# A change to a kernel

A Trainium2 kernel in Tile for eight cores. Each change is traced through the code before it is run; then its result is given, and at the end why.

## The inputs

From the reference program:

~~~python
kernel_name = 'mk_seq_postln_d1_jaxref_r4_906d6c'
~~~

The reference program's inputs, by name, type and shape, before any split over the cores:

~~~text
L0_attn_x: bfloat16 [8, 512, 256]
L0_attn_W_in: bfloat16 [256, 768]
L0_attn_b_in: bfloat16 [768]
L0_attn_short_w: bfloat16 [768, 3]
L0_attn_short_b: bfloat16 [768]
L0_attn_W1: bfloat16 [3, 64]
L0_attn_b1: bfloat16 [64]
L0_attn_f1: bfloat16 [64]
L0_attn_W2: bfloat16 [64, 64]
L0_attn_b2: bfloat16 [64]
L0_attn_f2: bfloat16 [64]
L0_attn_W3: bfloat16 [64, 256]
L0_attn_b3: bfloat16 [256]
L0_attn_filter_bias: bfloat16 [256]
L0_attn_W_out: bfloat16 [256, 256]
L0_attn_b_out: bfloat16 [256]
L0_ffn_gate_w: bfloat16 [16, 256]
L0_ffn_w1: bfloat16 [16, 128, 256]
L0_ffn_w3: bfloat16 [16, 128, 256]
L0_ffn_w2: bfloat16 [16, 256, 128]
L0_ffn_sw1: bfloat16 [128, 256]
L0_ffn_sw3: bfloat16 [128, 256]
L0_ffn_sw2: bfloat16 [256, 128]
~~~

## The kernel

This version passes the check below.

~~~python
import math
import ml_dtypes
import numpy as np
from concourse import mybir, bass
from concourse.libnrt import PhysicalAddress, get_dma_mask_from_physical, logical_to_physical_core_id
A = mybir.ActivationFunctionType
OP = mybir.AluOpType
F32, BF, F16, F32R = mybir.dt.float32, mybir.dt.bfloat16, mybir.dt.float16, mybir.dt.float32r
L, D, H = 512, 256, 128
RND = 12582912.0
TWO_PI = 6.283185
def input_shard_spec():
    s = ("core_a", "core_b", "hbm")
    return {
        "L0_attn_x": (s, None, None),
        "L0_ffn_w1": (s, None, None),
        "L0_ffn_w3": (s, None, None),
        "L0_ffn_w2": (s, None, None),
    }
def _consts():
    k = np.arange(256) + 0.5
    ang = 2 * np.pi * np.outer(np.arange(512), k) / 512
    f = np.concatenate([np.cos(ang), -np.sin(ang)], 1)
    part = lambda a: np.ascontiguousarray(a.reshape(-1, 128, a.shape[1]).transpose(1, 0, 2))
    fa = part(f[:256]).astype(np.float16)
    fb = part(-f[256:]).astype(np.float16)
    inv = part(f[:256].T).astype(np.float16)
    t = np.arange(L, dtype=np.float64) / (L - 1)
    i = np.arange(L, dtype=np.float64)
    ph = 1e-4 * 2 * np.pi * i / L
    pe = np.stack([t, np.cos(ph), -np.sin(ph), np.ones(L)])[:, ::-1] / (2 * np.pi)
    delta = np.abs(np.linspace(math.log(0.01) / 0.3, math.log(0.01) / 1.5, D))
    dec = np.exp(-t[:, None] * delta) * 2.0 ** (4 * (np.arange(L)[:, None] // 128))
    dec = part(dec).astype(np.float16)
    dout = part(np.exp(-delta[:, None] * (1 - t[None, :])) * 16.0).astype(np.float32)
    return dict(
        fa=fa, fb=fb, inv=inv, dec=dec, dout=dout,
        pe=np.ascontiguousarray(pe).astype(np.float32),
        i16=np.eye(128).astype(np.float16),
        ibf=np.eye(128).astype(ml_dtypes.bfloat16),
    )
def kernel(tc, ins, outs):
    nc = tc.nc
    V, S, G, T = nc.vector, nc.scalar, nc.gpsimd, nc.tensor
    I = {k.replace("L0_", ""): v for k, v in ins.items()}
    C = {k: nc.inline_tensor(v, name="c_" + k) for k, v in _consts().items()}
    with tc.tile_pool(name="sb", bufs=1) as sb, \
            tc.tile_pool(name="wk", bufs=3) as wk, \
            tc.tile_pool(name="dr", bufs=1, space=bass.MemoryType.DRAM) as dr, \
            tc.tile_pool(name="ps", bufs=1, space=bass.MemoryType.PSUM) as ps:
        def bank(dt=F32, tag="u", bufs=4):
            return ps.tile([128, 512 if dt in (F32, F32R) else 1024], dt, name="b_" + tag, tag=tag, bufs=bufs)
        fbank = lambda dt=F32: bank(dt, "f", 2)
        mbank = lambda dt=F32: bank(dt, "m", 2)
        mm = lambda out, l, r, st, sp: T.matmul(out, lhsT=l, rhs=r, start=st, stop=sp)
        p3 = lambda ap, n: ap.rearrange("p (a b) -> p a b", a=n)
        def load(eng, name, shape, src, dt=BF, dst=None):
            t_ = sb.tile(shape, dt, name=name)
            eng.dma_start(out=t_[:] if dst is None else dst(t_), in_=src)
            return t_
        def cload(eng, key, shape, dt):
            return load(eng, "k_" + key, shape, C[key][:], dt)
        junk = sb.tile([128, 512], BF, name="junk")
        V.memset(junk[:], 0.0)
        xn = load(nc.sync, "xn", [128, 4, 256], I["attn_x"][0].rearrange("(n p) d -> p n d", p=128))
        ibf = cload(nc.scalar, "ibf", [128, 128], BF)
        pe = sb.tile([128, 512], F32, name="pe")
        V.memset(pe[:], 0.0)
        w1f = sb.tile([128, 64], F32, name="w1f")
        V.memset(w1f[:], 0.0)
        f1b = load(nc.sync, "f1b", [4, 64], I["attn_f1"][:].unsqueeze(0).broadcast_to([4, 64]))
        w1a = load(nc.scalar, "w1a", [4, 64], I["attn_W1"][:], dst=lambda t_: t_[0:3, :])
        G.dma_start(out=w1a[3:4, :], in_=I["attn_b1"][:].unsqueeze(0))
        nc.sync.dma_start(out=pe[0:4, :], in_=C["pe"][:])
        wn = sb.tile([128, 2, 768], BF, name="wn")
        nc.scalar.dma_start(out=wn[:], in_=I["attn_W_in"][:].rearrange("(n p) w -> p n w", p=128))
        prm = sb.tile([6, 640], BF, name="prm")
        nc.sync.dma_start(out=prm[:, 0:384], in_=I["attn_short_w"][:].rearrange("(c p) k -> c (p k)", c=6))
        nc.scalar.dma_start(out=prm[:, 384:512], in_=I["attn_b_in"][:].rearrange("(c p) -> c p", c=6))
        G.dma_start(out=prm[:, 512:640], in_=I["attn_short_b"][:].rearrange("(c p) -> c p", c=6))
        w2a = load(nc.sync, "w2a", [65, 64], I["attn_W2"][:], dst=lambda t_: t_[0:64, :])
        G.dma_start(out=w2a[64:65, :], in_=I["attn_b2"][:].unsqueeze(0))
        sbz = sb.tile([128, 512], BF, name="sbz")
        V.memset(sbz[:], 0.0)
        G.dma_start(out=sbz[0:1, :], in_=I["attn_short_b"][256:768].unsqueeze(0))
        prm2 = sb.tile([2, 256], BF, name="prm2")
        G.dma_start(out=prm2[:, 0:128], in_=I["attn_filter_bias"][:].rearrange("(n p) -> n p", n=2))
        G.dma_start(out=prm2[:, 128:256], in_=I["attn_b_out"][:].rearrange("(n p) -> n p", n=2))
        warm = sb.tile([128, 2], F32, name="warm")
        V.memset(warm[:], 0.0)
        S.activation(warm[:, 1:2], warm[:, 0:1], A.Silu)
        f2b = load(nc.scalar, "f2b", [65, 64], I["attn_f2"][:].unsqueeze(0).broadcast_to([65, 64]))
        dec = cload(nc.sync, "dec", [128, 4, 256], F16)
        i16 = cload(nc.sync, "i16", [128, 128], F16)
        fa = cload(nc.scalar, "fa", [128, 2, 512], F16)
        e1 = load(nc.sync, "e1", [128, 2, 256], I["ffn_w1"][:].rearrange("e h d -> h e d"))
        e3 = load(nc.sync, "e3", [128, 2, 256], I["ffn_w3"][:].rearrange("e h d -> h e d"))
        e2 = load(nc.sync, "e2", [128, 2, 2, 128], I["ffn_w2"][:].rearrange("e (n p) h -> p e n h", p=128))
        w3a = load(G, "w3a", [65, 256], I["attn_W3"][:], F16, dst=lambda t_: t_[0:64, :])
        G.dma_start(out=w3a[64:65, :], in_=I["attn_b3"][:].unsqueeze(0))
        inv = cload(nc.sync, "inv", [128, 4, 256], F16)
        wo_b = load(nc.sync, "wo_b", [128, 2, 256], I["attn_W_out"][:].rearrange("(n p) w -> p n w", p=128))
        dout = cload(nc.sync, "dout", [128, 2, 512], F32)
        fb = cload(nc.sync, "fb", [128, 2, 512], F16)
        gw = load(nc.sync, "gw", [16, 256], I["ffn_gate_w"][:])
        s1 = load(nc.sync, "s1", [128, 256], I["ffn_sw1"][:])
        s3 = load(nc.sync, "s3", [128, 256], I["ffn_sw3"][:])
        s2 = load(nc.sync, "s2", [128, 2, 128], I["ffn_sw2"][:].rearrange("(n p) h -> p n h", p=128))
        ones = sb.tile([128, 128], BF, name="ones")
        V.memset(ones[:], 1.0)
        negh = sb.tile([128, 2], F32, name="negh")
        V.memset(negh[:], -0.5)
        epst = sb.tile([128, 1], F32, name="epst")
        V.memset(epst[:], 1e-5)
        rnd = sb.tile([128, 1], F32, name="rnd")
        V.memset(rnd[:], RND)
        xT = sb.tile([128, 2, 512], F16, name="xT")
        h1a = sb.tile([65, 512], F32, name="h1a")
        V.memset(h1a[64:65, :], 1.0)
        uT = sb.tile([128, 6, 514], F16, name="uT")
        V.memset(uT[:, :, 0:2], 0.0)
        xTb = sb.tile([128, 2, 512], F16, name="xTb")
        h2 = sb.tile([128, 4, 65], F16, name="h2")
        V.memset(h2[:, :, 64:65], 1.0)
        land = sb.tile([128, 8, 4, 256], BF, name="land")
        V.memset(land[:, :, 0, :], 0.0)
        V.tensor_tensor(w1f[0:4, :], w1a[:], f1b[:], OP.mult)
        G.memset(land[:, :, 2, :], 0.0)
        G.memset(land[:, :, 3, :], 0.0)
        def xpose(kc, copy):
            b = mbank(BF)
            for n in range(4):
                T.transpose(b[:, n * 128:n * 128 + 128], xn[:, n, kc * 128:kc * 128 + 128], ibf[:])
            copy(xT[:, kc, :], b[:, 0:512])
        par = sb.tile([128, 34], F32, name="par")
        parh = sb.tile([128, 18], F16, name="parh")
        dg = sb.tile([128, 6, 3, 128], F16, name="dg")
        def params():
            b = mbank(BF)
            for j in range(5):
                src = prm[:, j:384:3] if j < 3 else prm[:, 128 * j:128 * j + 128]
                T.transpose(b[:, 6 * j:6 * j + 6], src, ibf[0:6, 0:6])
            V.tensor_copy(parh[:], b[:, 0:18])
            V.tensor_copy(par[:, 0:30], b[:, 0:30])
        def params2_mm():
            b = fbank(BF)
            for j in range(2):
                T.transpose(b[:, 2 * j:2 * j + 2], prm2[:, 128 * j:128 * j + 128], ibf[0:2, 0:2])
            return b
        P_ = lambda j, c: par[:, 6 * j + c:6 * j + c + 1]
        fbias = par[:, 30:32]
        def diag(c0, eng):
            w = parh[:].rearrange("p (k c) -> p c k", k=3)[:, c0:c0 + 2, :]
            for c in range(2):
                eng.tensor_tensor(dg[:, c0 + c], ibf[:].unsqueeze(1).broadcast_to([128, 3, 128]),
                                  w[:, c, :].unsqueeze(2).broadcast_to([128, 3, 128]), OP.mult)
        def in_mm(c):
            b = bank()
            for kc in range(2):
                mm(b[:], wn[:, kc, 128 * c:128 * c + 128], xT[:, kc, :], kc == 0, kc == 1)
            return b
        def in_ev(c, b, eng):
            if eng is S:
                S.activation(uT[:, c, 2:514], b[:], A.Identity, bias=P_(3, c))
            else:
                V.tensor_scalar(uT[:, c, 2:514], b[:], P_(3, c), None, OP.add)
        red = {}
        def turns_tmp(key, src, np_, w):
            red[key] = wk.tile([np_, w], F32, name="tmp", tag="tmp")
            S.activation(red[key][:], src, A.Identity, bias=rnd[0:np_, :])
        def turns_sub(key, src, np_, w):
            n_ = sb.tile([np_, w], F32, name=key)
            V.scalar_tensor_tensor(n_[:], red[key][:], -RND, src, OP.add, OP.subtract)
            return n_
        w2f = sb.tile([65, 64], F32, name="w2f")
        K = [sb.tile([128, 1024], F16, name=f"K{i}") for i in range(2)]
        fh = [sb.tile([65, 512], F16, name=f"fh{i}") for i in range(2)]
        def keep_warm(b, n):
            for _ in range(n):
                mm(b[:], junk[:, 0:128], junk[:], True, True)
        def filt2_mm():
            b = fbank()
            for n in range(4):
                mm(b[:, 64 * n:64 * n + 64], h1a[:, 128 * n:128 * n + 128], w2f[:], True, True)
            return b
        def fh_mm(blk):
            b = fbank()
            if blk == 0:
                lst = [(0, fa, 0), (1, fa, 1)]
            else:
                lst = [(2, fa, 0), (3, fa, 1), (0, fb, 0), (1, fb, 1)]
            for j, (hc, f, c) in enumerate(lst):
                mm(b[0:65, :], h2[:, hc, :], f[:, c, :], j == 0, j == len(lst) - 1)
            return b
        def k_mm(blk, half):
            b = bank() if blk else fbank()
            for j in range(2):
                c = half * 2 + j
                mm(b[:, 256 * j:256 * j + 256], fh[blk][:, 128 * c:128 * c + 128], w3a[:], True, True)
            return b
        def k_evac(blk, half, b, eng):
            dst = K[blk][:, 512 * half:512 * half + 512]
            if eng is S:
                S.activation(dst, b[:], A.Copy, scale=2.0 ** -6)
            else:
                V.tensor_scalar(dst, b[:], 2.0 ** -6, None, OP.mult)
        vm = sb.tile([128, 4, 256], F16, name="vm")
        def conv_mm(n, part=None, b=None):
            if part != 1:
                b = bank()
                mm(b[:], ones[:], sbz[:], True, False)
            for c in (range(4) if part is None else (0, 1) if part == 0 else (2, 3)):
                for k in range(3):
                    mm(b[:, 128 * c:128 * c + 128], uT[:, 2 + c, 128 * n + k:128 * n + k + 128], dg[:, 2 + c, k, :], False, (c, k) == (3, 2))
            return b
        x1d = [sb.tile([128, 256], F16, name=f"x1d{n}") for n in range(4)]
        def conv_x1(n, b):
            V.tensor_tensor(x1d[n][:], b[:, 0:256], dec[:, n, :], OP.mult)
        def conv_vm(n, b):
            V.scalar_tensor_tensor(vm[:, n, :], b[:, 256:512], 2.0 ** (-4 - 4 * n), x1d[n][:], OP.mult, OP.mult)
        Vf = [sb.tile([128, 1024], F16, name=f"V{i}") for i in range(2)]
        def v_mm(blk, half):
            b = bank()
            for j in range(2):
                c = half * 2 + j
                for tcn in range(2):
                    mm(b[:, 256 * j:256 * j + 256], fa[:, tcn, 128 * c:128 * c + 128], vm[:, 2 * blk + tcn, :], tcn == 0, tcn == 1)
            return b
        def v_ev(blk, half, b):
            S.activation(Vf[blk][:, 512 * half:512 * half + 512], b[:], A.Copy, scale=0.25)
        x0 = sb.tile([128, 2, 512], F32R, name="x0")
        dx0 = sb.tile([128, 2, 512], F32, name="dx0")
        def x0_tap(c, k, eng):
            t_ = wk.tile([128, 512], F16, name=f"xt{k}")
            if eng is S:
                S.activation(t_[:], uT[:, c, k:k + 512], A.Identity, scale=P_(k, c))
                return t_
            eng.tensor_scalar(t_[:], uT[:, c, k:k + 512], P_(k, c), P_(4, c) if k == 2 else 0.0, OP.mult, OP.add)
            return t_
        def x0_add(ts, eng):
            eng.tensor_tensor(ts[0][:], ts[0][:], ts[1][:], OP.add)
        def x0_fin(c, blk, ts):
            tb = slice(256 * blk, 256 * blk + 256)
            G.tensor_tensor(x0[:, c, tb], ts[0][:, tb], ts[2][:, tb], OP.add)
        def x0_dec(c, blk):
            tb = slice(256 * blk, 256 * blk + 256)
            G.tensor_tensor(dx0[:, c, tb], x0[:, c, tb], dout[:, c, tb], OP.mult)
        def tr_mm(a1, a3, a2, b=None):
            b = mbank(BF) if b is None else b
            for n in range(2):
                T.transpose(b[:, 128 * n:128 * n + 128], a1(n), ibf[:])
                T.transpose(b[:, 256 + 128 * n:384 + 128 * n], a3(n), ibf[:])
                T.transpose(b[:, 512 + 128 * n:640 + 128 * n], a2(n), ibf[:])
            return b
        def tr_mm2(a1, a3, a2):
            b = tr_mm(a1, a3, a2, bank(BF))
            for kc in range(2):
                T.transpose(b[:, 768 + 16 * kc:784 + 16 * kc], gw[:, 128 * kc:128 * kc + 128], ibf[0:16, 0:16])
            return b
        mine = sb.tile([128, 2, 768], BF, name="mine")
        big = [sb.tile([128, 8, 768], BF, name=f"big{l}") for l in range(2)]
        shw = sb.tile([128, 768], BF, name="shw")
        gT = sb.tile([128, 2, 16], F16, name="gT")
        x2 = sb.tile([128, 4, 256], F16, name="x2")
        x2T = sb.tile([128, 2, 512], F16, name="x2T")
        cT = dr.tile([2, 16, 256], BF, name="cTd")
        cbc = sb.tile([128, 2, 16, 256], BF, name="cbc")
        m1 = sb.tile([128, 4, 1024], F16, name="m1")
        m0 = sb.tile([128, 2, 1024], F16, name="m0")
        P = [sb.tile([128, 1024], F16, name=f"P{i}") for i in range(3)]
        q4 = lambda ap: ap.rearrange("p (a b c) -> p a b c", a=2, b=2)
        def hsl(h):
            return slice(128 * h, 128 * h + 128)
        def mul_re(eng, dst, v, k, h):
            eng.tensor_tensor(p3(dst, 4)[:, :, hsl(h)], p3(v[:], 4)[:, :, hsl(h)], p3(k[:], 4)[:, :, hsl(h)], OP.mult)
        def mul_im(eng, dst, v, k, h):
            for r in range(2):
                eng.tensor_tensor(q4(dst)[:, r, :, hsl(h)], q4(v[:])[:, r, :, hsl(h)], q4(k[:])[:, 1 - r, :, hsl(h)], OP.mult)
        def cmul(eng, dst1, dst2, v, k):
            eng.tensor_tensor(dst1, v[:], k[:], OP.mult)
            eng.tensor_tensor(p3(dst2, 2), p3(v[:], 2), p3(k[:], 2)[:, ::-1, :], OP.mult)
        def csum(eng, dst, a, c, h=None):
            cut = (lambda t_, r: t_[:, 512 * r:512 * r + 512]) if h is None else (lambda t_, r: q4(t_)[:, r, :, hsl(h)])
            eng.tensor_tensor(cut(dst, 0), cut(a, 0), cut(a, 1), OP.subtract)
            eng.tensor_tensor(cut(dst, 1), cut(c, 0), cut(c, 1), OP.add)
        class LN:
            def __init__(self, src, dst):
                self.src, self.dst = src, dst
            def stats(self):
                st = wk.tile([128, 6], F32, name="st")
                V.bn_stats(st[:], self.src)
                self.mv = wk.tile([128, 2], F32, name="mv")
                V.bn_aggr(self.mv[:], st[:])
                self.rs = wk.tile([128, 1], F32, name="rs")
                ve = wk.tile([128, 1], F32, name="ve")
                V.tensor_scalar(ve[:], self.mv[:, 1:2], 1e-5, None, OP.add)
                G.tensor_tensor(self.rs[:], ve[:], negh[:, 0:1], OP.pow)
            def norm(self):
                V.tensor_scalar(self.dst, self.src, self.mv[:, 0:1], self.rs[:], OP.subtract, OP.mult)
            def norm_act(self):
                nm = wk.tile([128, 1], F32, name="nm")
                G.tensor_scalar(nm[:], self.mv[:, 0:1], -1.0, 0.0, OP.mult, OP.add)
                G.tensor_tensor(nm[:], nm[:], self.rs[:], OP.mult)
                S.activation(self.dst, self.src, A.Identity, bias=nm[:], scale=self.rs[:])
            def stats_act(self):
                st = wk.tile([128, 6], F32, name="st")
                V.bn_stats(st[:], self.src)
                self.mv = wk.tile([128, 2], F32, name="mv")
                V.bn_aggr(self.mv[:], st[:])
                self.rs = wk.tile([128, 1], F32, name="rs")
                sd = wk.tile([128, 1], F32, name="sd")
                S.activation(sd[:], self.mv[:, 1:2], A.Sqrt, bias=epst[:])
                V.reciprocal(self.rs[:], sd[:])
        y = [sb.tile([128, 2, 256], F32R, name=f"y{i}") for i in range(2)]
        def inv_mm(ps_, h):
            b = fbank()
            n = 4 * len(ps_)
            for i in range(n):
                c4 = i % 4
                mm(b[:, 0:256], ps_[i // 4][:, 256 * c4 + 128 * h:256 * c4 + 128 * h + 128], inv[:, c4, :], i == 0, i == n - 1)
            return b
        def y_ev(blk, h, b):
            V.tensor_tensor(y[blk][:, h, :], b[:, 0:256], dx0[:, h, 256 * blk:256 * blk + 256], OP.mult)
        def res_mm(n):
            b = mbank()
            for h in range(2):
                mm(b[:, 0:256], x0[:, h, 128 * n:128 * n + 128], wo2[:, h, :], h == 0, False)
            for kc in range(2):
                mm(b[:, 128 * kc:128 * kc + 128], xTb[:, kc, 128 * n:128 * n + 128], i16[:], False, False)
            return b
        def out_mm(n, h, b):
            blk, j = n // 2, n % 2
            mm(b[:, 0:256], y[blk][:, h, 128 * j:128 * j + 128], wo[:, h, :], False, h == 1)
        class LNPair:
            def __init__(self, srcs, dsts):
                self.srcs, self.dsts = srcs, dsts
                self.mv = wk.tile([128, 2, 2], F32, name="mvp")
                self.rs = wk.tile([128, 2], F32, name="rsp")
            def stats(self):
                st = [wk.tile([128, 6], F32, name=f"stp{j}") for j in range(2)]
                for j in range(2):
                    V.bn_stats(st[j][:], self.srcs[j])
                for j in range(2):
                    V.bn_aggr(self.mv[:, j, :], st[j][:])
                ve = wk.tile([128, 2], F32, name="vep")
                V.tensor_scalar(ve[:], self.mv[:, :, 1], 1e-5, None, OP.add)
                G.tensor_tensor(self.rs[:], ve[:], negh[:], OP.pow)
            def norm(self, j):
                V.tensor_scalar(self.dsts[j], self.srcs[j], self.mv[:, j, 0:1], self.rs[:, j:j + 1], OP.subtract, OP.mult)
        def x2t(n):
            bt = fbank(F16)
            for kc in range(2):
                T.transpose(bt[:, 128 * kc:128 * kc + 128], x2[:, n, 128 * kc:128 * kc + 128], i16[:])
            return bt
        def x2t_ev(n, bt):
            S.copy(x2T[:, :, 128 * n:128 * n + 128], p3(bt[:, 0:256], 2))
        bc = lambda ap: ap.broadcast_to([128, 2, 16])
        class Gate:
            def __init__(self, blk):
                self.blk = blk
            def logits(self):
                self.b = mbank()
                for j in range(2):
                    n = 2 * self.blk + j
                    for kc in range(2):
                        mm(self.b[:, 16 * j:16 * j + 16], x2T[:, kc, 128 * n:128 * n + 128], gT[:, kc, :], kc == 0, kc == 1)
            def top(self):
                l3 = p3(self.b[:, 0:32], 2)
                top = wk.tile([128, 2, 8], F32, name="top")
                for j in range(2):
                    V.max(top[:, j, :], self.b[:, 16 * j:16 * j + 16])
                self.th = wk.tile([128, 2, 16], F32, name="th")
                V.tensor_tensor(self.th[:], l3, bc(top[:, :, 0:1]), OP.subtract)
                S.activation(self.th[:], self.th[:], A.Tanh, scale=0.5)
                self.mk = wk.tile([128, 2, 16], F32, name="mk")
                V.tensor_tensor(self.mk[:], l3, bc(top[:, :, 3:4]), OP.is_ge)
            def weights(self):
                th, mk = self.th, self.mk
                den = wk.tile([128, 2, 16], F32, name="den")
                sm = wk.tile([128, 2, 1], F32, name="sm")
                self.cw = wk.tile([128, 2, 16], BF, name="cw")
                return [
                    lambda: (V.tensor_scalar(den[:], th[:], -1.0, 1.0, OP.mult, OP.add),
                             V.scalar_tensor_tensor(th[:], th[:], 1.0, mk[:], OP.add, OP.mult),
                             V.reciprocal(den[:], den[:])),
                    lambda: V.tensor_tensor(th[:], th[:], den[:], OP.mult),
                    lambda: V.tensor_reduce(sm[:], th[:], mybir.AxisListType.X, OP.add),
                    lambda: V.reciprocal(sm[:], sm[:]),
                    lambda: V.tensor_tensor(self.cw[:], th[:], bc(sm[:]), OP.mult),
                ]
            def spread(self):
                bt = mbank(BF)
                for j in range(2):
                    T.transpose(bt[0:16, 128 * j:128 * j + 128], self.cw[:, j, :], ibf[:])
                cs = wk.tile([16, 256], BF, name="cs")
                S.copy(cs[:], bt[0:16, 0:256])
                nc.sync.dma_start(out=cT[self.blk], in_=cs[:])
                for l in range(2):
                    es = slice(8 * l, 8 * l + 8)
                    nc.sync.dma_start(out=cbc[:, self.blk, es], in_=cT[self.blk, es].unsqueeze(0).broadcast_to([128, 8, 256]))
        act = sb.tile([128, 2, 17, 256], BF, name="act")
        def up(blk, u):
            ba, bb = bank(), bank()
            units = [shw[:]] if u == 0 else [big[(u - 1) // 4][:, 2 * ((u - 1) % 4) + i, :] for i in range(2)]
            lo = 16 if u == 0 else 2 * (u - 1)
            n = len(units)
            dst = act[:, blk, lo:lo + n, :]
            xs = slice(256 * blk, 256 * blk + 256)
            for (bk, off) in ((ba, 0), (bb, 256)):
                for i, w in enumerate(units):
                    for kc in range(2):
                        mm(bk[:, 256 * i:256 * i + 256], w[:, off + 128 * kc:off + 128 * kc + 128], x2T[:, kc, xs], kc == 0, kc == 1)
            sl = wk.tile([128, 512], BF, name="sl")
            S.activation(sl[:, 0:256 * n], ba[:, 0:256 * n], A.Silu)
            V.tensor_tensor(dst, p3(sl[:, 0:256 * n], n), p3(bb[:, 0:256 * n], n), OP.mult)
        def cmb(blk, u, eng):
            lo = 2 * (u - 1)
            dst = act[:, blk, lo:lo + 2, :]
            eng.tensor_tensor(dst, dst, cbc[:, blk, lo:lo + 2, :], OP.mult)
        fin = sb.tile([128, 4, 256], BF, name="fin")
        def down(n):
            blk, j = n // 2, n % 2
            b = fbank()
            r = b[:, 0:256]
            for kc in range(2):
                mm(b[:, 128 * kc:128 * kc + 128], x2T[:, kc, 128 * n:128 * n + 128], i16[:], kc == 0, False)
            for i in range(17):
                e = (16, *range(16))[i]
                w = shw[:, 512:768] if e == 16 else big[e // 8][:, e % 8, 512:768]
                mm(r, act[:, blk, e, 128 * j:128 * j + 128], w, False, i == 16)
            return LN(r, fin[:, n, :])
        pieces = ((0, 2), (2, 3), (3, 4))
        def send(cc, k):
            n0, n1 = pieces[k]
            r = cc.sems[k]
            for arm in tc.SwitchCoreId([mybir.EngineType.Pool], n=256):
                rank = arm.logical % 8
                phys = lambda q: logical_to_physical_core_id(arm.logical - rank + q, arm.node_id_4, trn_type="TRN2")
                pd = phys(0)
                if rank != 0:
                    pa = PhysicalAddress.from_phys(pd)
                    m = get_dma_mask_from_physical(arm.pa.phys % 128, pd % 128)
                    cc.remote_dma(land[:, rank, n0:n1], fin[:, n0:n1], remote_sem=r, pid=pa.pnc, routing_id=pa.rid, dma_engine_mask=m)
                else:
                    tot = sum(bin(get_dma_mask_from_physical(phys(q) % 128, pd % 128)).count("1") for q in range(1, 8))
                    if k == 0:
                        cc.wait_entry_barrier(synchronizes=[land[:]])
                    cc.wait_inc(r, tot, acquire=[land[:, :, n0:n1]])
        def store(k):
            o = outs[0][:].rearrange("b (n p) d -> p b n d", p=128)
            n0, n1 = pieces[k]
            nc.sync.dma_start(out=o[:, 0, n0:n1], in_=fin[:, n0:n1])
            for n in range(n0, n1):
                nc.sync.dma_start(out=o[:, 1:5, n], in_=land[:, 1:5, n])
                (nc.scalar if n == 3 else nc.sync).dma_start(out=o[:, 5:8, n], in_=land[:, 5:8, n])
        ET = mybir.EngineType
        order = tc.manual_schedule(engines={ET.PE, ET.Activation, ET.DVE, ET.Pool})
        order.__enter__()
        keep_warm(fbank(), 5)
        xpose(0, V.tensor_copy)
        xpose(1, V.tensor_copy)
        V.memset(land[:, :, 1, :], 0.0)
        b1 = fbank()
        mm(b1[0:64, :], w1f[:], pe[:], True, True)
        params()
        turns_tmp("n1", b1[0:64, :], 64, 512)
        bu = {2: in_mm(2)}
        n1 = turns_sub("n1", b1[0:64, :], 64, 512)
        in_ev(2, bu[2], S)
        for c in (3, 4, 5):
            bu[c] = in_mm(c)
        S.activation(h1a[0:64, :], n1[:], A.Sin, scale=-TWO_PI)
        V.scalar_tensor_tensor(w2f[:], w2a[:], 1.0 / (2 * math.pi), f2b[:], OP.mult, OP.mult)
        in_ev(3, bu[3], V)
        diag(2, V)
        in_ev(4, bu[4], S)
        in_ev(5, bu[5], S)
        diag(4, G)
        bu[0] = in_mm(0)
        wo = sb.tile([128, 2, 256], F32R, name="wo")
        wo2 = sb.tile([128, 2, 256], F32R, name="wo2")
        b2 = filt2_mm()
        turns_tmp("n2", b2[:, 0:256], 128, 256)
        cv = [conv_mm(0)]
        in_ev(0, bu[0], S)
        bp = params2_mm()
        n2 = turns_sub("n2", b2[:, 0:256], 128, 256)
        V.tensor_copy(par[:, 30:34], bp[:, 0:4])
        S.activation(h2[:, :, 0:64], p3(n2[:], 4), A.Sin, scale=-TWO_PI)
        ts0 = [x0_tap(0, 0, S), x0_tap(0, 1, S), x0_tap(0, 2, G)]
        for h in range(2):
            G.tensor_scalar(wo2[:, h, :], wo_b[:, h, :], fbias[:, h:h + 1], 0.0, OP.mult, OP.add)
        x0_add(ts0, G)
        cv.append(conv_mm(1))
        conv_x1(0, cv[0])
        conv_vm(0, cv[0])
        bf0 = fh_mm(0)
        bu[1] = in_mm(1)
        conv_x1(1, cv[1])
        conv_vm(1, cv[1])
        S.copy(fh[0][:], bf0[0:65, :])
        in_ev(1, bu[1], S)
        for kc in range(2):
            V.tensor_scalar(xTb[:, kc, :], xT[:, kc, :], par[:, 32 + kc:33 + kc], None, OP.add)
        bk = [k_mm(0, 0), k_mm(0, 1)]
        bv = [v_mm(0, 0), v_mm(0, 1)]
        k_evac(0, 1, bk[1], V)
        k_evac(0, 0, bk[0], S)
        v_ev(0, 0, bv[0])
        ts1 = [x0_tap(1, k, V) for k in range(3)]
        v_ev(0, 1, bv[1])
        V.tensor_tensor(ts1[0][:, 0:256], ts1[0][:, 0:256], ts1[1][:, 0:256], OP.add)
        bt = [tr_mm(*[(lambda n, t_=t_: t_[:, l, 128 * n:128 * n + 128]) for t_ in (e1, e3)], lambda n: e2[:, l, n, :]) for l in range(2)]
        S.copy(mine[:, 0, :], bt[0][:, 0:768])
        S.copy(mine[:, 1, :], bt[1][:, 0:768])
        x0_fin(0, 0, ts0)
        x0_dec(0, 0)
        x0_fin(1, 0, ts1)
        x0_dec(1, 0)
        gather = tc.collective(replica_groups=[list(range(8))], shared_outs=[big[0][:], big[1][:]], sems=2)
        cc = gather.__enter__()
        cast = lambda l: cc.remote_dma_broadcast_einops(big[l][:], mine[:, l, :], remote_sem=cc.sems[l], repeat="R p f -> S p R f")
        incs = [cast(0), cast(1)]
        mul_re(V, m0[:, 0, :], Vf[0], K[0], 0)
        mul_im(V, m0[:, 1, :], Vf[0], K[0], 0)
        mul_re(V, m0[:, 0, :], Vf[0], K[0], 1)
        csum(V, P[0], m0[:, 0, :], m0[:, 1, :], 0)
        mul_im(V, m0[:, 1, :], Vf[0], K[0], 1)
        csum(V, P[0], m0[:, 0, :], m0[:, 1, :], 1)
        bf1 = fh_mm(1)
        S.copy(fh[1][:], bf1[0:65, :])
        S.copy(wo[:], wo_b[:])
        ib = [inv_mm(P[0:1], 0)]
        cv = {2: conv_mm(2, 0)}
        ib.append(inv_mm(P[0:1], 1))
        y_ev(0, 0, ib[0])
        rb = [res_mm(0), res_mm(1)]
        y_ev(0, 1, ib[1])
        for h in range(2):
            for j in range(2):
                out_mm(j, h, rb[j])
        bk = [k_mm(1, 0), k_mm(1, 1)]
        k_evac(1, 0, bk[0], S)
        k_evac(1, 1, bk[1], S)
        ln = LNPair([rb[j][:, 0:256] for j in range(2)], [x2[:, j, :] for j in range(2)])
        ln.stats()
        conv_mm(2, 1, cv[2])
        bt = tr_mm2(lambda n: s1[:, 128 * n:128 * n + 128], lambda n: s3[:, 128 * n:128 * n + 128], lambda n: s2[:, n, :])
        S.copy(shw[:], bt[:, 0:768])
        for kc in range(2):
            S.copy(gT[:, kc, :].rearrange("p (l r) -> p l r", l=2), bt[:, 768 + 16 * kc:784 + 16 * kc].rearrange("p (r l) -> p l r", l=2))
        conv_x1(2, cv[2])
        conv_vm(2, cv[2])
        cv[3] = conv_mm(3)
        ln.norm(0)
        ln.norm(1)
        conv_x1(3, cv[3])
        conv_vm(3, cv[3])
        V.tensor_tensor(ts1[0][:, 256:512], ts1[0][:, 256:512], ts1[1][:, 256:512], OP.add)
        bx = [x2t(0), x2t(1)]
        x2t_ev(0, bx[0])
        x2t_ev(1, bx[1])
        G.tensor_tensor(m1[:, 0, :], Vf[0][:], K[1][:], OP.mult)
        cc.wait_inc(cc.sems[0], incs[0], acquire=[big[0][:]])
        G.tensor_tensor(p3(m1[:, 1, :], 2), p3(Vf[0][:], 2), p3(K[1][:], 2)[:, ::-1, :], OP.mult)
        csum(G, P[1], m1[:, 0, :], m1[:, 1, :])
        for c in range(2):
            x0_fin(c, 1, (ts0, ts1)[c])
            x0_dec(c, 1)
        cc.wait_inc(cc.sems[1], incs[1], acquire=[big[1][:]])
        gather.__exit__(None, None, None)
        ga = Gate(0)
        ga.logits()
        up(0, 0)
        ga.top()
        gw_ = ga.weights()
        bv = [v_mm(1, 0), v_mm(1, 1)]
        v_ev(1, 0, bv[0])
        v_ev(1, 1, bv[1])
        gw_[0]()
        up(0, 1)
        gw_[1]()
        V.tensor_tensor(m1[:, 2, 0:512], Vf[1][:, 0:512], K[0][:, 0:512], OP.mult)
        gw_[2]()
        V.tensor_tensor(m1[:, 2, 512:1024], Vf[1][:, 512:1024], K[0][:, 512:1024], OP.mult)
        gw_[3]()
        V.tensor_tensor(P[2][:, 0:512], m1[:, 2, 0:512], m1[:, 2, 512:1024], OP.subtract)
        gw_[4]()
        up(0, 2)
        V.tensor_tensor(p3(m1[:, 3, :], 2), p3(Vf[1][:], 2), p3(K[0][:], 2)[:, ::-1, :], OP.mult)
        up(0, 3)
        V.tensor_tensor(P[2][:, 0:512], P[2][:, 0:512], P[1][:, 0:512], OP.add)
        V.tensor_tensor(P[2][:, 512:1024], m1[:, 3, 0:512], m1[:, 3, 512:1024], OP.add)
        up(0, 4)
        V.tensor_tensor(P[2][:, 512:1024], P[2][:, 512:1024], P[1][:, 512:1024], OP.add)
        ga.spread()
        rb = [res_mm(2), res_mm(3)]
        ib = [inv_mm(P[2:3], 0), inv_mm(P[2:3], 1)]
        up(0, 5)
        y_ev(1, 0, ib[0])
        y_ev(1, 1, ib[1])
        for h in range(2):
            for j in range(2):
                out_mm(2 + j, h, rb[j])
        ln = LNPair([rb[j][:, 0:256] for j in range(2)], [x2[:, 2 + j, :] for j in range(2)])
        ln.stats()
        up(0, 6)
        ln.norm(0)
        ln.norm(1)
        up(0, 7)
        up(0, 8)
        bx = [x2t(2), x2t(3)]
        x2t_ev(2, bx[0])
        x2t_ev(3, bx[1])
        gb = Gate(1)
        gb.logits()
        gb.top()
        up(1, 0)
        gw_ = gb.weights()
        gw_[0]()
        for u in (2, 4, 6, 8):
            cmb(0, u, G)
        cmb(0, 1, V)
        gw_[1]()
        up(1, 1)
        gw_[2]()
        cmb(0, 3, V)
        gw_[3]()
        cmb(0, 5, V)
        gw_[4]()
        up(1, 2)
        cmb(0, 7, V)
        up(1, 3)
        gb.spread()
        l0 = down(0)
        up(1, 4)
        l0.stats()
        up(1, 5)
        l0.norm()
        l1 = down(1)
        for u in (2, 4):
            cmb(1, u, G)
        up(1, 6)
        l1.stats()
        cmb(1, 1, V)
        up(1, 7)
        l1.norm()
        cmb(1, 3, V)
        up(1, 8)
        for u in (5, 6, 7, 8):
            cmb(1, u, V)
        S.activation(warm[:, 1:2], warm[:, 0:1], A.Sqrt)
        l2 = down(2)
        l2.stats_act()
        l2.norm()
        l3 = down(3)
        l3.stats_act()
        l3.norm()
        order.__exit__(None, None, None)
        with tc.collective(replica_groups=[list(range(8))], shared_outs=[land[:]], sems=3, alternate_barrier_sems=True) as cc:
            for k in range(3):
                send(cc, k)
                store(k)
~~~

## The check

Each version is built for the chip and then run in the instruction-level simulator with its race detector on. The run must end, and the outputs must be finite and agree with the reference within bounds. A version can fail by a data race, a semaphore race, a deadlock, NaN or inf, wrong values, a read of memory that it has not written, or a refusal by the build. The simulator fills memory that was never written with NaN and refuses most reads of bytes that still belong to an earlier tile. Tile gives a tile its slot at its first write; tiles of one tag take their slots in the order in which the code first writes them, while other ready work may be reordered; a deadlock over slots is found when the kernel is built.

## Change 1, to the kernel above

~~~diff
--- before.py
+++ after.py
@@ -126,7 +126,6 @@
         V.memset(land[:, :, 0, :], 0.0)
         V.tensor_tensor(w1f[0:4, :], w1a[:], f1b[:], OP.mult)
         G.memset(land[:, :, 2, :], 0.0)
-        G.memset(land[:, :, 3, :], 0.0)
         def xpose(kc, copy):
             b = mbank(BF)
             for n in range(4):
@@ -429,7 +428,7 @@
                 w = shw[:, 512:768] if e == 16 else big[e // 8][:, e % 8, 512:768]
                 mm(r, act[:, blk, e, 128 * j:128 * j + 128], w, False, i == 16)
             return LN(r, fin[:, n, :])
-        pieces = ((0, 2), (2, 3), (3, 4))
+        pieces = ((0, 1), (1, 2), (2, 3), (3, 4))
         def send(cc, k):
             n0, n1 = pieces[k]
             r = cc.sems[k]
@@ -500,8 +499,15 @@
         conv_vm(1, cv[1])
         S.copy(fh[0][:], bf0[0:65, :])
         in_ev(1, bu[1], S)
+        trm = lambda l: tr_mm(*[(lambda n, t_=t_: t_[:, l, 128 * n:128 * n + 128]) for t_ in (e1, e3)], lambda n: e2[:, l, n, :])
+        bt = [trm(0)]
+        V.tensor_copy(mine[:, 0, :], bt[0][:, 0:768])
         for kc in range(2):
             V.tensor_scalar(xTb[:, kc, :], xT[:, kc, :], par[:, 32 + kc:33 + kc], None, OP.add)
+        gather = tc.collective(replica_groups=[list(range(8))], shared_outs=[big[0][:], big[1][:]], sems=2)
+        cc = gather.__enter__()
+        cast = lambda l: cc.remote_dma_broadcast_einops(big[l][:], mine[:, l, :], remote_sem=cc.sems[l], repeat="R p f -> S p R f")
+        incs = [cast(0)]
         bk = [k_mm(0, 0), k_mm(0, 1)]
         bv = [v_mm(0, 0), v_mm(0, 1)]
         k_evac(0, 1, bk[1], V)
@@ -509,66 +515,63 @@
         v_ev(0, 0, bv[0])
         ts1 = [x0_tap(1, k, V) for k in range(3)]
         v_ev(0, 1, bv[1])
-        V.tensor_tensor(ts1[0][:, 0:256], ts1[0][:, 0:256], ts1[1][:, 0:256], OP.add)
-        bt = [tr_mm(*[(lambda n, t_=t_: t_[:, l, 128 * n:128 * n + 128]) for t_ in (e1, e3)], lambda n: e2[:, l, n, :]) for l in range(2)]
-        S.copy(mine[:, 0, :], bt[0][:, 0:768])
+        V.tensor_tensor(ts1[0][:], ts1[0][:], ts1[1][:], OP.add)
+        bf1 = fh_mm(1)
+        bt.append(trm(1))
+        S.copy(fh[1][:], bf1[0:65, :])
         S.copy(mine[:, 1, :], bt[1][:, 0:768])
         x0_fin(0, 0, ts0)
         x0_dec(0, 0)
         x0_fin(1, 0, ts1)
         x0_dec(1, 0)
-        gather = tc.collective(replica_groups=[list(range(8))], shared_outs=[big[0][:], big[1][:]], sems=2)
-        cc = gather.__enter__()
-        cast = lambda l: cc.remote_dma_broadcast_einops(big[l][:], mine[:, l, :], remote_sem=cc.sems[l], repeat="R p f -> S p R f")
-        incs = [cast(0), cast(1)]
+        incs.append(cast(1))
+        for c in range(2):
+            x0_fin(c, 1, (ts0, ts1)[c])
+            x0_dec(c, 1)
         mul_re(V, m0[:, 0, :], Vf[0], K[0], 0)
         mul_im(V, m0[:, 1, :], Vf[0], K[0], 0)
         mul_re(V, m0[:, 0, :], Vf[0], K[0], 1)
         csum(V, P[0], m0[:, 0, :], m0[:, 1, :], 0)
         mul_im(V, m0[:, 1, :], Vf[0], K[0], 1)
         csum(V, P[0], m0[:, 0, :], m0[:, 1, :], 1)
-        bf1 = fh_mm(1)
-        S.copy(fh[1][:], bf1[0:65, :])
+        cv = {2: conv_mm(2, 0)}
+        ib = [inv_mm(P[0:1], 0)]
+        bk = [k_mm(1, 0), k_mm(1, 1)]
+        rb = [res_mm(0)]
+        ib.append(inv_mm(P[0:1], 1))
+        rb.append(res_mm(1))
+        k_evac(1, 0, bk[0], S)
+        k_evac(1, 1, bk[1], S)
         S.copy(wo[:], wo_b[:])
-        ib = [inv_mm(P[0:1], 0)]
-        cv = {2: conv_mm(2, 0)}
-        ib.append(inv_mm(P[0:1], 1))
         y_ev(0, 0, ib[0])
-        rb = [res_mm(0), res_mm(1)]
         y_ev(0, 1, ib[1])
+        V.tensor_tensor(m1[:, 0, :], Vf[0][:], K[1][:], OP.mult)
         for h in range(2):
             for j in range(2):
                 out_mm(j, h, rb[j])
-        bk = [k_mm(1, 0), k_mm(1, 1)]
-        k_evac(1, 0, bk[0], S)
-        k_evac(1, 1, bk[1], S)
         ln = LNPair([rb[j][:, 0:256] for j in range(2)], [x2[:, j, :] for j in range(2)])
         ln.stats()
         conv_mm(2, 1, cv[2])
+        cv[3] = conv_mm(3)
         bt = tr_mm2(lambda n: s1[:, 128 * n:128 * n + 128], lambda n: s3[:, 128 * n:128 * n + 128], lambda n: s2[:, n, :])
         S.copy(shw[:], bt[:, 0:768])
         for kc in range(2):
             S.copy(gT[:, kc, :].rearrange("p (l r) -> p l r", l=2), bt[:, 768 + 16 * kc:784 + 16 * kc].rearrange("p (r l) -> p l r", l=2))
         conv_x1(2, cv[2])
         conv_vm(2, cv[2])
-        cv[3] = conv_mm(3)
         ln.norm(0)
         ln.norm(1)
         conv_x1(3, cv[3])
         conv_vm(3, cv[3])
-        V.tensor_tensor(ts1[0][:, 256:512], ts1[0][:, 256:512], ts1[1][:, 256:512], OP.add)
         bx = [x2t(0), x2t(1)]
         x2t_ev(0, bx[0])
         x2t_ev(1, bx[1])
-        G.tensor_tensor(m1[:, 0, :], Vf[0][:], K[1][:], OP.mult)
         cc.wait_inc(cc.sems[0], incs[0], acquire=[big[0][:]])
         G.tensor_tensor(p3(m1[:, 1, :], 2), p3(Vf[0][:], 2), p3(K[1][:], 2)[:, ::-1, :], OP.mult)
         csum(G, P[1], m1[:, 0, :], m1[:, 1, :])
-        for c in range(2):
-            x0_fin(c, 1, (ts0, ts1)[c])
-            x0_dec(c, 1)
         cc.wait_inc(cc.sems[1], incs[1], acquire=[big[1][:]])
         gather.__exit__(None, None, None)
+        G.memset(land[:, :, 3, :], 0.0)
         ga = Gate(0)
         ga.logits()
         up(0, 0)
@@ -588,20 +591,20 @@
         gw_[4]()
         up(0, 2)
         V.tensor_tensor(p3(m1[:, 3, :], 2), p3(Vf[1][:], 2), p3(K[0][:], 2)[:, ::-1, :], OP.mult)
-        up(0, 3)
         V.tensor_tensor(P[2][:, 0:512], P[2][:, 0:512], P[1][:, 0:512], OP.add)
         V.tensor_tensor(P[2][:, 512:1024], m1[:, 3, 0:512], m1[:, 3, 512:1024], OP.add)
-        up(0, 4)
+        up(0, 3)
         V.tensor_tensor(P[2][:, 512:1024], P[2][:, 512:1024], P[1][:, 512:1024], OP.add)
         ga.spread()
         rb = [res_mm(2), res_mm(3)]
         ib = [inv_mm(P[2:3], 0), inv_mm(P[2:3], 1)]
-        up(0, 5)
+        up(0, 4)
         y_ev(1, 0, ib[0])
         y_ev(1, 1, ib[1])
         for h in range(2):
             for j in range(2):
                 out_mm(2 + j, h, rb[j])
+        up(0, 5)
         ln = LNPair([rb[j][:, 0:256] for j in range(2)], [x2[:, 2 + j, :] for j in range(2)])
         ln.stats()
         up(0, 6)
@@ -638,17 +641,18 @@
         up(1, 5)
         l0.norm()
         l1 = down(1)
-        for u in (2, 4):
+        for u in (2, 4, 6):
             cmb(1, u, G)
+        cmb(1, 1, V)
+        cmb(1, 3, V)
         up(1, 6)
+        cmb(1, 5, V)
         l1.stats()
-        cmb(1, 1, V)
         up(1, 7)
+        cmb(1, 7, V)
+        up(1, 8)
+        cmb(1, 8, V)
         l1.norm()
-        cmb(1, 3, V)
-        up(1, 8)
-        for u in (5, 6, 7, 8):
-            cmb(1, u, V)
         S.activation(warm[:, 1:2], warm[:, 0:1], A.Sqrt)
         l2 = down(2)
         l2.stats_act()
@@ -657,7 +661,7 @@
         l3.stats_act()
         l3.norm()
         order.__exit__(None, None, None)
-        with tc.collective(replica_groups=[list(range(8))], shared_outs=[land[:]], sems=3, alternate_barrier_sems=True) as cc:
-            for k in range(3):
+        with tc.collective(replica_groups=[list(range(8))], shared_outs=[land[:]], sems=4, alternate_barrier_sems=True) as cc:
+            for k in range(4):
                 send(cc, k)
                 store(k)
~~~

### Trace

1. The hunks, in order.
- Setup: the early Pool memset of `land[:, :, 3, :]` goes.
- `pieces`: four single-row pieces instead of three.
- After `in_ev(1, ...)`: `trm(0)` (tag m), a VectorE copy to `mine[:, 0]`, the gather opened, `cast(0)`.
- Middle: full-width `ts1` add; `fh_mm(1)` (tag f) and the second-half `x0_fin`/`x0_dec` earlier; `trm(1)` (tag m) now behind `fh_mm(1)`; `conv_mm(2, 0)`, `k_mm(1, *)`, `conv_mm(3)` (tag u) and `inv_mm` (tag f) reordered; product `m1[:, 0]` moves from Pool to VectorE; the `land` memset lands after `gather.__exit__`.
- Block 0 experts: `up(0, 3)`, `up(0, 4)`, `up(0, 5)` shift by one place.
- Block 1 tail: Pool takes `cmb(1, u)` for u = 2, 4, 6; VectorE takes 1, 3, 5, 7, 8, interleaved with `up(1, 6..8)`.
- Final collective: `sems=4`, `range(4)`.

2. Setup memset and final collective. Is `land[:, :, 3, :]` still written before it is stored? The Pool memset now follows `gather.__exit__` and covers all eight ranks. It precedes `send` in program order, and `cc.wait_entry_barrier(synchronizes=[land[:]])` at k = 0 still names the whole tile. Rows 0, 1 and 2 keep their memsets. Pieces (0,1), (1,2), (2,3), (3,4) cover rows 0 to 3 once, semaphores 0 to 3 exist in `sems=4`, and each wait total `tot` counts seven senders per piece as before. Closed.

3. Early `cast(0)`. Who writes `mine[:, 0, :]`? `V.tensor_copy(mine[:, 0, :], bt[0][:, 0:768])`, before the cast, from a bf16 bank of 1024 elements. VectorE reads PSUM and writes SBUF, which the Trainium skill's PSUM page permits. `mine[:, 1, :]` is written by `S.copy` before `incs.append(cast(1))`. Each cast has its own semaphore, and `incs[0]`, `incs[1]` keep their indices for the two `wait_inc` calls. Closed.

4. Tag m, two slots. The order is xpose(0), xpose(1), params, trm(0), trm(1), res(0), res(1), logits. trm(0) needs xpose(1) evacuated, done by VectorE long before. trm(1) needs the `params` bank, copied to `parh` and `par` earlier. res(0) needs `mine[:, 0]` copied by VectorE; res(1) needs `mine[:, 1]` copied by ScalarE. All these readers precede in their own queues with no wait on the new bank. No cycle.

5. Tag f, two slots. The order is k_mm(0,0), k_mm(0,1), fh_mm(1), inv 0, inv 1, x2t(0), x2t(1). `fh_mm(1)` follows both `k_evac(0, *)` lines. inv 0 and inv 1 need the second key bank and the `fh[1]` bank read: `S.copy(fh[1][:], ...)` stands before the products. x2t banks need `y_ev(0, 0)` and `y_ev(0, 1)`, issued before. No cycle.

6. Tag u, four slots. v(0,0) and v(0,1) are evacuated by ScalarE. Then cv2, k(1,0), k(1,1), cv3 and tr_mm2 are allocated. The fifth needs one released: `k_evac(1, 0, bk[0], S)` stands before `S.copy(wo...)`, needs only `k_mm`, and nothing on ScalarE ahead of it waits for tr_mm2. `out_mm` needs `wo` and `y_ev`; `y_ev` needs `dx0` and `inv_mm`, all earlier on their queues. cv2 stays open across `inv_mm` and `res_mm`, but these write other banks, so the `first_mm` clearing over one bank does not reach it. No cycle.

7. Product moves. `V.tensor_tensor(m1[:, 0, :], Vf[0][:], K[1][:], ...)` reads `K[1]` after both `k_evac(1, *)` on ScalarE; operands are SBUF fp16. The Pool `csum` into `P[1]` comes later and is a cross-engine read that Tile orders. The full-width `ts1[0]` add precedes both `x0_fin` halves, and `ts0` is summed by `x0_add`. `K[0]`, `Vf[0]` and `dout` are written earlier. Closed.

8. Block 0 shifts. `P[2][:, 0:512]` reads `m1[:, 2]`, differenced before, and `P[1]` from Pool. `spread` takes an m bank; res(2) and res(3) need the logits bank (read by `top`) and the spread bank (read by `S.copy(cs...)`), both already queued. `out_mm` before `up(0, 5)` waits for `y_ev`, which VectorE runs after the `up(0, 4)` product. `cmb(0, u)` is untouched, and every `up(0, u)` precedes it. Closed.

9. Block 1 tail: does each `cmb(1, u)` follow its `up(1, u)`? `up(1, 0)` to `up(1, 5)` come before `l1 = down(1)`. Then, in written order: `cmb(1, 2, G)`, `cmb(1, 4, G)`, `cmb(1, 6, G)`, `cmb(1, 1, V)`, `cmb(1, 3, V)`, `up(1, 6)`, `cmb(1, 5, V)`, `up(1, 7)`, `cmb(1, 7, V)`, `up(1, 8)`, `cmb(1, 8, V)`. Units 1 to 5, 7 and 8 follow their writers. Unit 6 does not.
For u = 6, `lo = 2 * (u - 1)` is 10, so `eng.tensor_tensor(dst, dst, cbc[:, blk, lo:lo + 2, :], OP.mult)` reads `act[:, 1, 10:12, :]`. The writer of those bytes is `up(1, 6)`, with `lo = 10` and `dst = act[:, 1, 10:12, :]`, and it is traced afterwards.

10. Is there any earlier writer of `act[:, 1, 10:12, :]`? `act` is one tile with `bufs=1`. The `up(0, *)` calls write index 0 of its second axis; `up(1, 0)` writes entry 16, and `up(1, 1..5)` write entries 0 to 9. No memset touches `act`. So the Pool multiply reads bytes that nothing has written.

11. Could the order be repaired by dependency tracking? Tile derives dependencies from program order: the later `up(1, 6)` write becomes a write after the Pool read and waits for it. That removes a race but fixes the read ahead of the write on every schedule. After it, `up(1, 6)` overwrites the products, so entries 10 and 11 would enter `down(2)` and `down(3)` without their gate weights: a second fault, later, in values only.

12. Weighing. No slot cycle, semaphore fault or illegal operand shows in steps 2 to 8. The fault met first, and certain on every schedule, is the read of `act[:, 1, 10:12, :]` before its only write. The simulator fills such bytes with NaN, so the same fault could also surface as a NaN in the Pool product; the missing gate weights rank below it. The forecast is a failure by a read of never-written memory.

Verdict before the run: it reads memory that it has not written, or goes out of bounds (chance of passing: 3 in 100).

### Result

The version read memory that it had not written, or went out of bounds.

~~~text
concourse.bass_interp.WorkerFailure: Worker process crashed during simulation: 1 (exit code 1), 7 (exit code 1)
Worker 1 raised RuntimeError: Attempt to read data for sbuf tensor act_225 (id: 77) accessed memory that's uninitialized
(The other workers' errors are in this exception's `raised`, and on stderr.)
~~~

## Trying a fix

Steps 9 and 10 found this fault: worker 1's uninitialized read of `act_225` (id 77) is the Pool multiply of `act[:, 1, 10:12, :]`. The 6 added to `for u in (2, 4, 6):` caused it. Its call must follow `up(1, 6)`, still on Pool.

~~~diff
--- before.py
+++ after.py
@@ -642,9 +642,10 @@
         l0.norm()
         l1 = down(1)
-        for u in (2, 4, 6):
+        for u in (2, 4):
             cmb(1, u, G)
         cmb(1, 1, V)
         cmb(1, 3, V)
         up(1, 6)
+        cmb(1, 6, G)
         cmb(1, 5, V)
         l1.stats()
~~~

Every `cmb(1, u)` now follows its `up(1, u)`, and `down(2)` and `down(3)` still follow all of them, with each unit weighted once. Pool waits for the VectorE product of `up(1, 6)`, which needs nothing from Pool's later `pow` in `l1.stats()`, so no cycle forms. No tile is added. What remains is a fault behind the first one, in the four-piece final collective or the values; none shows in the code. Chance of passing: 91 in 100.

The patched version passed the check.

The run confirms that the move of the unit 6 multiply behind `up(1, 6)` is enough in the simulator; the patched version was not run on a chip. The patch cures the fault and gives up no part of the change: unit 6 stays on Pool, and only the illegal early place goes. Moving `up(1, 6)` ahead of the Pool loop would also give the right order, but no run tested it.

## Why change 1 failed

The rule comes from the code and the check: only `up` writes `act` without reading it first, `cmb` multiplies it in place, and the simulator refuses such a multiply's read of SBUF bytes never written.

In the passing kernel, `for u in (5, 6, 7, 8):` stood after `up(1, 8)`, so the unit 6 multiply followed its writer.

A chip would be harmed (not run): `up(1, 6)` would overwrite the early result, and entries 10 and 11 of `act` would reach `down(2)` and `down(3)` without gate weights.

The trace in hindsight. Step 9 decided it, and step 10 excluded any other writer. The result settles that the refused read comes before any NaN check, which step 12 had left open. Step 11's second fault, the missing gate weights, is absent from the patched version, because the multiply there follows the write. The pass of the patched version, in the simulator, supports the slot, memset and semaphore closings of steps 2 to 8; it says nothing about the chip.

To carry over. When a call that reads a slice, such as an in-place multiply, or the call that writes the slice is moved, check for every unit index that the writing call stands earlier in program order; dependency tracking preserves a read written too early.
